# A change to a kernel

A Trainium2 kernel in Tile. Each change is traced through the code before it is run; then its result is given, and at the end why.

## The reference

~~~python
import numpy as np
import jax
import jax.numpy as jnp
def _softmax(x, axis=-1):
    return jax.nn.softmax(x, axis=axis)
def _gelu(x):
    return jax.nn.gelu(x, approximate=True)
def _silu(x):
    return jax.nn.silu(x)
def _sigmoid(x):
    return jax.nn.sigmoid(x)
def _layernorm(x, axis=-1, eps=1e-05):
    m = jnp.mean(x, axis=axis, keepdims=True)
    v = jnp.var(x, axis=axis, keepdims=True)
    return (x - m) / jnp.sqrt(v + eps)
def _scatter_add(tgt, idx, src, axis=0):
    return tgt.at[idx].add(src)
def _segment_sum(src, seg, n):
    return jax.ops.segment_sum(src, seg, n)
kernel_name = 'mk_gnn_preln_d2_gnn_r8_32da44'
def setup_inputs(seed: int=0):
    np.random.seed(seed)
    _w = jnp.asarray
    def _rec_inputs():
        import jax
        import jax.numpy as jnp
        _gk = jax.random.key(seed)
        x = -0.000202 + 1 * jax.random.normal(jax.random.fold_in(_gk, 1), (6250, 64), jnp.float32)
        src = jax.random.randint(jax.random.fold_in(_gk, 2), (200000,), 0, 6250, jnp.int32)
        dst = jax.random.randint(jax.random.fold_in(_gk, 3), (200000,), 0, 6250, jnp.int32)
        _o = jnp.argsort(dst, stable=True)
        src = src[_o]
        dst = dst[_o]
        edge_attr_64 = -8.16379e-05 + 0.999858 * jax.random.normal(jax.random.fold_in(_gk, 12), (200000, 64), jnp.float32)
        return (x, src, dst, edge_attr_64)
    x, src, dst, edge_attr_64 = _rec_inputs()
    def _L0_gnn_setup():
        import jax, jax.numpy as jnp
        import numpy as np
        N_NODES = 12500
        N_EDGES = 150000
        D = 64
        key = jax.random.key(seed)
        k1, k2, k3 = jax.random.split(key, 3)
        x = jax.random.normal(k1, (N_NODES, D), dtype=jnp.float32)
        edge_index = jax.random.randint(k2, (2, N_EDGES), 0, N_NODES, dtype=jnp.int64)
        W = jax.random.normal(k3, (D, D), dtype=jnp.float32) / np.sqrt(D)
        b = jnp.zeros((D,), dtype=jnp.float32)
        return {'x': x, 'edge_index': edge_index, 'W': W, 'b': b}
    _L0_gnn_all = _L0_gnn_setup()
    _L0_gnn_in = {k: v for k, v in _L0_gnn_all.items() if k in ('W', 'b')}
    del _L0_gnn_all
    def _L1_gnn_setup():
        import jax, jax.numpy as jnp
        import numpy as np
        N_NODES = 12500
        N_EDGES = 200000
        D = 64
        def _mlp(x, W1, b1, W2, b2):
            return jnp.dot(jax.nn.relu(jnp.dot(x, W1) + b1), W2) + b2
        key = jax.random.key(seed)
        ks = jax.random.split(key, 12)
        s = lambda fan_in: 1.0 / np.sqrt(fan_in)
        return {'node_x': jax.random.normal(ks[0], (N_NODES, D), jnp.float32), 'edge_x': jax.random.normal(ks[1], (N_EDGES, D), jnp.float32), 'sources': jax.random.randint(ks[2], (N_EDGES,), 0, N_NODES), 'targets': jax.random.randint(ks[3], (N_EDGES,), 0, N_NODES), 'msg_W1': jax.random.normal(ks[4], (3 * D, D), jnp.float32) * s(3 * D), 'msg_b1': jnp.zeros((D,), jnp.float32), 'msg_W2': jax.random.normal(ks[5], (D, D), jnp.float32) * s(D), 'msg_b2': jnp.zeros((D,), jnp.float32), 'upd_W1': jax.random.normal(ks[6], (2 * D, D), jnp.float32) * s(2 * D), 'upd_b1': jnp.zeros((D,), jnp.float32), 'upd_W2': jax.random.normal(ks[7], (D, D), jnp.float32) * s(D), 'upd_b2': jnp.zeros((D,), jnp.float32)}
    _L1_gnn_all = _L1_gnn_setup()
    _L1_gnn_in = {k: v for k, v in _L1_gnn_all.items() if k in ('msg_W1', 'msg_b1', 'msg_W2', 'msg_b2', 'upd_W1', 'upd_b1', 'upd_W2', 'upd_b2')}
    del _L1_gnn_all
    return {'x': x, 'src': src, 'dst': dst, 'edge_attr_64': edge_attr_64, 'L0_gnn_W': _L0_gnn_in['W'], 'L0_gnn_b': _L0_gnn_in['b'], 'L1_gnn_msg_W1': _L1_gnn_in['msg_W1'], 'L1_gnn_msg_b1': _L1_gnn_in['msg_b1'], 'L1_gnn_msg_W2': _L1_gnn_in['msg_W2'], 'L1_gnn_msg_b2': _L1_gnn_in['msg_b2'], 'L1_gnn_upd_W1': _L1_gnn_in['upd_W1'], 'L1_gnn_upd_b1': _L1_gnn_in['upd_b1'], 'L1_gnn_upd_W2': _L1_gnn_in['upd_W2'], 'L1_gnn_upd_b2': _L1_gnn_in['upd_b2']}
def reference(x, src, dst, edge_attr_64, L0_gnn_W, L0_gnn_b, L1_gnn_msg_W1, L1_gnn_msg_b1, L1_gnn_msg_W2, L1_gnn_msg_b2, L1_gnn_upd_W1, L1_gnn_upd_b1, L1_gnn_upd_W2, L1_gnn_upd_b2):
    import jax
    import jax.numpy as jnp
    def _L0_gnn_ref(x, edge_index, W, b):
        import jax, jax.numpy as jnp
        import numpy as np
        N_NODES = 12500
        N_EDGES = 150000
        D = 64
        n = x.shape[0]
        row, col = (edge_index[0], edge_index[1])
        ones = jnp.ones((edge_index.shape[1],), dtype=x.dtype)
        deg = jax.ops.segment_sum(ones, col, num_segments=n) + 1.0
        dis = jax.lax.rsqrt(deg)
        h = x @ W
        norm = dis[row] * dis[col]
        msg = h[row] * norm[:, None]
        agg = jax.ops.segment_sum(msg, col, num_segments=n)
        agg = agg + h * (dis * dis)[:, None]
        out = agg + b
        return x + jax.nn.gelu(out, approximate=False)
    def _L1_gnn_ref(node_x, edge_x, sources, targets, msg_W1, msg_b1, msg_W2, msg_b2, upd_W1, upd_b1, upd_W2, upd_b2):
        import jax, jax.numpy as jnp
        import numpy as np
        N_NODES = 12500
        N_EDGES = 200000
        D = 64
        def _mlp(x, W1, b1, W2, b2):
            return jnp.dot(jax.nn.relu(jnp.dot(x, W1) + b1), W2) + b2
        num_nodes = node_x.shape[0]
        source_x = jnp.take(node_x, sources, axis=0)
        target_x = jnp.take(node_x, targets, axis=0)
        message_in = jnp.concatenate((source_x, target_x, edge_x), axis=1)
        message_x = _mlp(message_in, msg_W1, msg_b1, msg_W2, msg_b2)
        agg = jax.ops.segment_sum(message_x, targets, num_segments=num_nodes)
        update_in = jnp.concatenate((agg, node_x), axis=1)
        return _mlp(update_in, upd_W1, upd_b1, upd_W2, upd_b2)
    edge_index = jnp.stack([src, dst])
    h = jnp.maximum(_layernorm(x, axis=-1), 0.0)
    x = x + _L0_gnn_ref(h, edge_index, L0_gnn_W, L0_gnn_b)
    h = jnp.maximum(_layernorm(x, axis=-1), 0.0)
    x = x + _L1_gnn_ref(h, edge_attr_64, src, dst, L1_gnn_msg_W1, L1_gnn_msg_b1, L1_gnn_msg_W2, L1_gnn_msg_b2, L1_gnn_upd_W1, L1_gnn_upd_b1, L1_gnn_upd_W2, L1_gnn_upd_b2)
    return x
_drawn_inputs = setup_inputs
def setup_inputs(seed=0):
    import zlib
    import numpy as np
    out = dict(_drawn_inputs(seed))
    spreads = {'L0_gnn_b': (0.0, 0.522),
     'L1_gnn_msg_b1': (0.0, 0.1),
     'L1_gnn_msg_b2': (0.0, 0.1),
     'L1_gnn_upd_b1': (0.0, 0.8),
     'L1_gnn_upd_b2': (0.0, 0.606)}
    factors = {}
    for name, (base, spread) in spreads.items():
        noise = np.random.default_rng([zlib.crc32(name.encode()), seed]).standard_normal(out[name].shape)
        drawn = base * np.exp(spread * noise) if base else spread * noise
        out[name] = jnp.asarray(drawn.astype(out[name].dtype))
    for name, factor in factors.items():
        out[name] = (out[name] * factor).astype(out[name].dtype)
    return out
~~~

## The kernel

This version passes the check below. Parts that the changes do not touch are left out, as marked.

~~~python
from contextlib import ExitStack
import concourse.bass as bass
import concourse.tile as tile
from concourse import bass_isa, mybir
from concourse.bass import ds
from concourse.masks import make_identity
from concourse._compat import with_exitstack
F32 = mybir.dt.float32
# ... lines 9 to 14 stand in the diff
PSUM = bass.MemoryType.PSUM
DRAM = bass.MemoryType.DRAM
DVE = mybir.EngineType.DVE
P = 128
# ... lines 19 to 25 stand in the diff
SJ = 28
SE = P * SJ
CAP = 120
RW_ = 72
@with_exitstack
def kernel_body(
    ctx: ExitStack,
    tc: tile.TileContext,
    x: bass.AP,
    src: bass.AP,
    dst: bass.AP,
    edge_attr: bass.AP,
    w0: bass.AP,
    b0: bass.AP,
    mw1: bass.AP,
    mb1: bass.AP,
    mw2: bass.AP,
    mb2: bass.AP,
    uw1: bass.AP,
    ub1: bass.AP,
    uw2: bass.AP,
    ub2: bass.AP,
    out: bass.AP,
):
    nc = tc.nc
    N, D = x.shape
    (E,) = src.shape
    NQ = N // P
    LAST = N - NQ * P
    Q = NQ + 1
    NP = (Q + 1) * P
    C = -(-E // CE)
    TAIL = E - CE
    DONE = ((C - 1) * CE - TAIL) // J
    assert 0 < LAST < P and E > CE and ((C - 1) * CE - TAIL) % J == 0
    EB = NS * SE
    CD = -(-(E - EB) // CE)
    DDONE = (EB + (CD - 1) * CE - TAIL) // J
    assert EB < TAIL and (EB + (CD - 1) * CE - TAIL) % J == 0
    assert RP * RB * RI == E
    NB = -(-(Q * P // G) // P)
    PW = P // (2 * G)
    KA, KB = Q * G, Q * 2 * G
    EPS = 1e-5
    NG = 7
    STEPS = NG + 2
    groups = [(q, min(4, Q - q)) for q in range(0, Q, 4)]
    def reach(e):
        return e * N // E - 48
    order, least_of = [], {}
    taken = ended = 0
    for i in range(1, CD + 1):
        order.append("chunk")
        while taken * CD < NS * STEPS * i:
            order.append("step")
            taken += 1
        s = taken // STEPS
        while ended < len(groups):
            top = sum(groups[ended]) * P
            if i < CD and reach(min(EB + i * CE, TAIL)) < top or s < NS and reach(s * SE) < top:
                break
            if i < CD:
                least_of[NS + i] = top
            if s < NS:
                least_of[s] = top
            order.append("end")
            ended += 1
    order += ["end"] * (len(groups) - ended)
    const = ctx.enter_context(tc.tile_pool(name="const", bufs=1))
    dram = ctx.enter_context(tc.tile_pool(name="dram", bufs=1, space=DRAM))
    def edges(v, c0, c1, e0=0):
        return v[e0 + c0 * CE : e0 + c1 * CE].rearrange("(c p j) -> p c j", p=P, j=J)
    def tail(v):
# ... lines 99 to 104 stand in the diff
    nc.sync.dma_start(dstr, dst.rearrange("(p b i) -> p b i", b=RB, i=RI))
    xs = const.tile([P, Q, D], F32, name="xs")
    nc.vector.memset(xs[:, NQ:, :], 0.0)
    nc.scalar.dma_start(xs[:, :NQ, :], x[: NQ * P].rearrange("(q p) d -> p q d", p=P))
    nc.scalar.dma_start(xs[:LAST, NQ, :], x[NQ * P :])
    w0_sb = const.tile([D, D], F32, name="w0_sb")
    nc.sync.dma_start(w0_sb, w0)
    b0_sb = const.tile([P, D], F32, name="b0_sb")
    nc.sync.dma_start(b0_sb, b0[None, :].to_broadcast([P, D]))
    w1a = const.tile([D, D], F32, name="w1a")
    nc.sync.dma_start(w1a, mw1[:D])
    srcd = const.tile([P, CD, J], I32, name="srcd")
    nc.scalar.dma_start(srcd[:, : CD - 1, :], edges(src, 0, CD - 1, EB))
    nc.scalar.dma_start(srcd[:, CD - 1, :], tail(src))
    def with_bias(name, w, b):
        t = const.tile([D + 1, D], F32, name=name)
# ... lines 121 to 138 left out
    iota = const.tile([P, P], F32, name="iota")
    nc.gpsimd.iota(iota, pattern=[[1, P]], base=0, channel_multiplier=0,
                   allow_small_or_imprecise_dtypes=True)
    iota_h = const.tile([P, P], BF16, name="iota_h")
    nc.vector.tensor_copy(iota_h, iota)
# ... lines 144 to 146 left out
    nc.gpsimd.iota(iota_k, pattern=[[1, KB]], base=1, channel_multiplier=0,
# ... lines 148 to 150 left out
    ones = const.tile([P, P], F32, name="ones")
    nc.vector.memset(ones, 1.0)
    w2u = const.tile([D + 1, D], F32, name="w2u")
    with tc.tile_pool(name="wu", bufs=1) as pool, tc.tile_pool(name="wu_ps", bufs=1, space=PSUM) as psum:
# ... lines 155 to 161 left out
    def layernorm_relu(pool, v, h, n):
        mean = pool.tile([P, n], F32, name="mean")
        nc.vector.tensor_reduce(mean, v, AX.X, ALU.add)
        nc.vector.tensor_scalar(mean, mean, 1.0 / D, None, op0=ALU.mult)
        xc = pool.tile([P, n, D], F32, name="xc")
        nc.vector.tensor_tensor(xc, v, mean[:, :, None].to_broadcast([P, n, D]), ALU.subtract)
        nc.scalar.activation(h, xc, AF.Square)
        var = pool.tile([P, n], F32, name="var")
        nc.vector.tensor_reduce(var, h, AX.X, ALU.add)
        std = pool.tile([P, n], F32, name="std")
        nc.scalar.activation(std, var, AF.Sqrt, bias=eps_sb, scale=1.0 / D)
        rstd = pool.tile([P, n], F32, name="rstd")
        nc.vector.reciprocal(rstd, std)
        nc.vector.scalar_tensor_tensor(h, xc, 0.0, rstd[:, :, None].to_broadcast([P, n, D]),
                                       op0=ALU.max, op1=ALU.mult)
    def bank(psum, bufs=3):
        return psum.tile([P, 512], F32, name="bank", bufs=bufs)
    def feature_major(psum, h, q0, n, bufs=3):
        for i, (q, k) in enumerate(blocks(4, n)):
# ... lines 181 to 186 left out
    def blocks(step, end=Q):
        return [(q, min(step, end - q)) for q in range(0, end, step)]
    xh = kp.tile([P, Q, D], F32, name="xh")
    dis = const.tile([P, Q], F32, name="dis")
    x1 = xs
    hT = const.tile([D + 1, NP], F32, name="hT")
# ... lines 193 to 197 left out
    zero = kp.tile([P, 7 * RW_], F32, name="zero")
# ... lines 199 to 207 left out
    def set_dis(pool, pdeg):
        deg = pool.tile([P, Q], F32, name="deg1")
        nc.vector.tensor_scalar(deg, pdeg, 1.0, None, op0=ALU.add)
        nc.scalar.activation(deg, deg, AF.Sqrt)
        nc.vector.reciprocal(dis, deg)
    def set_gs(psum, gs):
        for q, n in blocks(8):
# ... lines 215 to 218 left out
            nc.vector.tensor_tensor(gs[:, q : q + n, :], ph[:, :n, :],
                                    dis[:, q : q + n, None].to_broadcast([P, n, D]), ALU.mult)
    def node_steps(pool, psum, t, q0, n):
        s = slice(q0, q0 + n)
        nc.vector.tensor_mul(t, t, dis[:, s, None].to_broadcast([P, n, D]))
        nc.vector.tensor_add(t, t, b0_sb[:, None, :].to_broadcast([P, n, D]))
# ... lines 225 to 231 left out
        nc.vector.tensor_reduce(mean, v, AX.X, ALU.add)
        nc.vector.tensor_scalar(mean, mean, 1.0 / D, None, op0=ALU.mult)
        xc = pool.tile([P, 7, D], F32, name="xc")[:, :n]
        nc.vector.tensor_tensor(xc, v, mean[:, :, None].to_broadcast([P, n, D]), ALU.subtract)
# ... lines 236 to 239 left out
        nc.vector.tensor_reduce(var, h, AX.X, ALU.add)
        yield "act"
        std = pool.tile([P, 7], F32, name="std")[:, :n]
        nc.scalar.activation(std, var, AF.Sqrt, bias=eps_sb, scale=1.0 / D)
# ... lines 244 to 246 left out
        nc.vector.scalar_tensor_tensor(h, xc, 0.0, rstd[:, :, None].to_broadcast([P, n, D]),
                                       op0=ALU.max, op1=ALU.mult)
        for q, k in blocks(4, n):
# ... lines 250 to 252 left out
                nc.tensor.transpose(pt[:, i, :], h[:, q + i, :], ident)
            yield "act"
            nc.scalar.copy(hT[:D, (q0 + q) * P : (q0 + q + k) * P],
                           pt[:, :k, :].rearrange("d q p -> d (q p)"))
        yield "pe"
        pn = bank(psum)[:, : n * D].rearrange("p (q d) -> p q d", d=D)
        for i in range(n):
            nc.tensor.matmul(pn[:, i, :], hT[:D, (q0 + i) * P : (q0 + i + 1) * P], w1a,
                             start=True, stop=True)
        yield "act"
        a = pool.tile([P, 7, D], F32, name="a1")[:, :n]
        nc.scalar.copy(a, pn)
        nc.sync.dma_start(table1[q0 * P : (q0 + n) * P, :].rearrange("(q p) d -> p q d", p=P), a)
    key_a = kp.tile([P, NB * P], F32, name="key_a")
    key_b = kp.tile([P, NB * P // 2], F32, name="key_b")
    KS = 8
# ... lines 269 to 274 stand in the diff
    with tc.tile_pool(name="tb", bufs=1) as tb:
        ti = tb.tile([P, 4], I32, name="ti")
        nc.gpsimd.iota(ti[:, :1], pattern=[[0, 1]], base=0, channel_multiplier=1)
        nc.vector.tensor_scalar(ti[:, 1:2], ti[:, :1], KS - 1, None, op0=ALU.bitwise_and)
        nc.vector.tensor_scalar(ti[:, 2:3], ti[:, :1], 3, None, op0=ALU.arith_shift_right)
        tf = tb.tile([P, 3], F32, name="tf")
        nc.vector.tensor_copy(tf[:, :2], ti[:, 1:3])
        nc.vector.tensor_scalar(tf[:, 2:], tf[:, :1], float(KS - 1), None, op0=ALU.is_equal)
        num = tb.tile([P, P], I32, name="num")
        nc.gpsimd.iota(num, pattern=[[1, P]], base=0, channel_multiplier=0)
        nbit = tb.tile([P, KS, P], I32, name="nbit")
        for k in range(KS - 1):
            nc.vector.tensor_scalar(nbit[:, k, :], num, k, 1, op0=ALU.arith_shift_right,
                                    op1=ALU.bitwise_and)
        nc.vector.tensor_tensor(nbit[:, KS - 1, :], num, ti[:, 1:2].to_broadcast([P, P]),
                                ALU.arith_shift_right)
        nc.vector.tensor_scalar(nbit[:, KS - 1, :], nbit[:, KS - 1, :], 1, None,
                                op0=ALU.bitwise_and)
        own = tb.tile([P, 2, P], F32, name="own")
        nc.vector.tensor_reduce(own[:, 0, :], nbit[:, : KS - 1, :].rearrange("p k n -> p n k"),
                                AX.X, ALU.add)
        nc.vector.tensor_scalar(own[:, 0, :], own[:, 0, :], -2.0, float(KS + 1), op0=ALU.mult,
                                op1=ALU.add)
# ... lines 298 to 422 stand in the diff
            nc.gpsimd.memset(t[:, :, KS - 1, :], 1.0)
# ... lines 424 to 444 stand in the diff
                    for to, c in ((e * P, slice(0, P)), (2 * P + e * (GS - P), slice(P, GS))):
                        nc.sync.dma_start(
                            bits_d[b0_ + j].rearrange("w i k s -> (w i) k s")[:, :, to : to + c.stop - c.start],
                            lo[e::2, j, :, c])
            ka = oh.tile([P, 2, P], F32, name="ka", bufs=2)
            nc.vector.scalar_tensor_tensor(ka[:, :n], hi[:, :n, :P], float(G), d4[:, :n, :P],
                                           op0=ALU.mult, op1=ALU.add)
            kb = oh.tile([P, 2, GS - P], F32, name="kb", bufs=2)
            nc.vector.scalar_tensor_tensor(kb[:, :n], hi[:, :n, P:], float(2 * G), d4[:, :n, P:],
                                           op0=ALU.mult, op1=ALU.add)
            nc.vector.tensor_scalar(kb[:, :n], kb[:, :n], odd, None, op0=ALU.add)
            kt = oh.tile([P, 2, 2, P], F16, name="kt", bufs=2)
            nc.vector.scalar_tensor_tensor(kt[:, 0, :n], ka[:, :n], 1.0, ok[:, :n, :P],
                                           op0=ALU.add, op1=ALU.mult)
            for i in range(2):
                c = slice(i * (GS - P), (i + 1) * (GS - P))
                nc.vector.scalar_tensor_tensor(kt[:, 1, :n, c], kb[:, :n], 1.0, ok[:, :n, P:],
                                               op0=ALU.add, op1=ALU.mult)
            for i, to in enumerate((key_a, key_b)):
                pk = psum.tile([P, 2, P], F16, name="pk")
                for j in range(n):
                    nc.tensor.transpose(pk[:, j, :], kt[:, i, j, :], ident_h)
                if i < 1:
                    nc.vector.tensor_copy(to[:, b0_ * P : (b0_ + n) * P],
                                          pk[:, :n].rearrange("p b g -> p (b g)"))
                else:
                    pkv = pk[:, :n].rearrange("p b (g two) -> p (b g) two", two=2)
                    c = slice(b0_ * P // 2, (b0_ + n) * P // 2)
# ... lines 473 to 485 stand in the diff
    at_i = const.tile([1, NS + CD], I32, name="at_i")
    more_i = const.tile([1, 1], I32, name="more_i")
    nc.vector.memset(more_i, 1)
    flag = kp.tile([P, NS + 1], F32, name="flag")
    bits = kp.tile([P, NS, SJ, 2], I32, name="bits")
    hib = kp.tile([P, NS, SJ], BF16, name="hib")
    with tc.tile_pool(name="win", bufs=1) as win, \
         tc.tile_pool(name="win_ps", bufs=1, space=PSUM) as psum:
        dstd = win.tile([P, CD, J], I32, name="dstd")
        nc.sync.dma_start(dstd[:, : CD - 1, :], edges(dst, 0, CD - 1, EB))
        nc.sync.dma_start(dstd[:, CD - 1, :], tail(dst))
        dstb = win.tile([P, NS, SJ], I32, name="dstb")
        srcb = win.tile([P, NS, SJ], I32, name="srcb")
        nc.sync.dma_start(dstb, dst[:EB].rearrange("(s p j) -> p s j", p=P, j=SJ))
        nc.scalar.dma_start(srcb, src[:EB].rearrange("(s p j) -> p s j", p=P, j=SJ))
# ... lines 501 to 508 left out
        base = win.tile([P, NS + CD], F32, name="base")
        nc.vector.tensor_copy(base, pbase)
        nc.vector.tensor_scalar(at_i, base[:1], float(NP - P), 0.0, op0=ALU.min, op1=ALU.max)
        off = win.tile([P, CD, J], F32, name="off")
        nc.vector.tensor_tensor(off, dstd, base[:, NS:, None].to_broadcast([P, CD, J]), ALU.subtract)
        offb = win.tile([P, NS, SJ], F32, name="offb")
        nc.vector.tensor_tensor(offb, dstb, base[:, :NS, None].to_broadcast([P, NS, SJ]),
                                ALU.subtract)
        first = off[:, :, 0:1].to_broadcast([P, CD, J])
        last = off[:, :, J - 1 : J].to_broadcast([P, CD, J])
        nc.vector.tensor_tensor(sel, off, first, ALU.not_equal)
# ... lines 520 to 525 left out
        for i, top_ in least_of.items():
            nc.gpsimd.memset(want[:, i : i + 1], float(top_))
        nc.vector.tensor_tensor(want, base, want, ALU.is_lt)
        nc.vector.tensor_reduce(more[:, 5:], want, AX.X, ALU.max)
        nc.vector.tensor_reduce(more[:, 4:5], third.rearrange("p c j -> p (c j)"), AX.X, ALU.max)
        for i, v in enumerate((off.rearrange("p c j -> p (c j)"),
                               offb.rearrange("p s j -> p (s j)"))):
            nc.vector.tensor_reduce(more[:, i : i + 1], v, AX.X, ALU.max)
            nc.vector.tensor_reduce(more[:, 2 + i : 3 + i], v, AX.X, ALU.min)
        nc.vector.tensor_scalar(more[:, :2], more[:, :2], float(P), None, op0=ALU.is_ge)
        nc.vector.tensor_scalar(more[:, 2:4], more[:, 2:4], 0.0, None, op0=ALU.is_lt)
        nc.vector.tensor_reduce(flag[:, NS:], more, AX.X, ALU.max)
        nc.vector.tensor_reduce(nsel, sel, AX.X, ALU.add)
# ... lines 539 to 542 left out
        nc.vector.tensor_scalar(bits[:, :, :, 0], srcb, P - 1, None, op0=ALU.bitwise_and)
        nc.vector.tensor_scalar(srcb, srcb, 7, None, op0=ALU.arith_shift_right)
        nc.vector.tensor_copy(hib, srcb)
    class General:
        def __init__(self, pool):
            self.dsti = pool.tile([P, C, J], I32, name="dsti", bufs=1)
            self.srci = pool.tile([P, C, J], I32, name="srci", bufs=1)
            nc.sync.dma_start(self.dsti[:, : C - 1, :], edges(dst, 0, C - 1))
            nc.sync.dma_start(self.dsti[:, C - 1, :], tail(dst))
            nc.scalar.dma_start(self.srci[:, : C - 1, :], edges(src, 0, C - 1))
            nc.scalar.dma_start(self.srci[:, C - 1, :], tail(src))
            self.dstf = pool.tile([P, C, J], F32, name="dstf", bufs=1)
            self.rel = pool.tile([P, C, J], F32, name="rel", bufs=1)
            self.at = pool.tile([P, C], F32, name="at", bufs=1)
            self.at_i = pool.tile([1, C], I32, name="at_ig", bufs=1)
            with tc.tile_pool(name="gw", bufs=1) as win:
# ... lines 559 to 561 left out
                nc.vector.tensor_reduce(least, self.dstf, AX.X, ALU.min, negate=True)
                nc.vector.tensor_reduce(most, self.dstf, AX.X, ALU.max)
# ... lines 564 to 567 left out
                nc.vector.tensor_scalar(self.at, nleast, -1.0, None, op0=ALU.mult)
                span = win.tile([P, C], F32, name="span")
                nc.vector.tensor_add(span, amost, nleast)
                widest = win.tile([1, 1], I32, name="widest")
                nc.vector.tensor_reduce(widest, span[:1], AX.X, ALU.max)
                quot = win.tile([1, 1], I32, name="quot")
                nc.vector.tensor_scalar(quot, widest, 7, None, op0=ALU.arith_shift_right)
                passes_sb = pool.tile([1, 1], I32, name="passes_sb", bufs=1)
                nc.vector.tensor_scalar(passes_sb, quot, 1.0, None, op0=ALU.add)
            nc.vector.memset(self.dsti[:DONE, C - 1, :], -1)
            nc.vector.memset(self.dstf[:DONE, C - 1, :], -1.0)
            self.passes = nc.values_load(
                passes_sb[0:1, 0:1], min_val=1, max_val=NP // P + 1,
                skip_runtime_bounds_check_because="it is a span of node numbers / 128 + 1")
        def windows(self):
            nc.vector.tensor_tensor(self.rel, self.dstf,
                                    self.at[:, :, None].to_broadcast([P, C, J]), ALU.subtract)
            nc.vector.tensor_scalar(self.at_i, self.at[:1], float(NP - P), 0.0, op0=ALU.min,
                                    op1=ALU.max)
        def next_windows(self):
            nc.vector.tensor_scalar(self.at, self.at, float(P), None, op0=ALU.add)
    def window_of(at_i, c):
        return nc.values_load(at_i[0:1, c : c + 1], engines=[DVE], min_val=0, max_val=NP - P,
                              skip_runtime_bounds_check_because="it is clamped to this range")
    def one_hot(pool, c, rel):
        m = pool.tile([P, J, P], F32, name="m", bufs=3)
        for j in range(J):
            nc.vector.tensor_scalar(m[:, j, :], iota, rel[:, c, j : j + 1], None, op0=ALU.is_equal)
        return m
    def gather(pool, c, srci, table, bufs=4):
        g = pool.tile([P, J, D], F32, name="g", bufs=bufs)
        for j in range(J):
            nc.gpsimd.indirect_dma_start(
                out=g[:, j, :], out_offset=None, in_=table[:, :],
                in_offset=bass.IndirectOffsetOnAxis(ap=srci[:, c, j : j + 1], axis=0))
        return g
    def section_events(pool, psum, at, pace, placed):
        qs = pool.tile([P, Q, SJ], BF16, name="qs", bufs=1)
        nc.vector.tensor_copy(qs, iota_h[:, :Q, None].to_broadcast([P, Q, SJ]))
# ... lines 607 to 609 left out
        shift = pool.tile([P, 7], I32, name="shift", bufs=1)
        nc.gpsimd.iota(shift, pattern=[[1, 7]], base=0, channel_multiplier=0)
        spare = pool.tile([P, SJ], F32, name="spare", bufs=1)
        nc.gpsimd.iota(spare, pattern=[[P, SJ]], base=CAP * Q, channel_multiplier=1,
                       allow_small_or_imprecise_dtypes=True)
        class Section:
# ... lines 616 to 619 left out
            def mark(self):
                self.has = pool.tile([P, Q, SJ + 1], BF16, name="has", bufs=1)
                nc.vector.tensor_tensor(self.has[:, :, 1:],
                                        hib[:, self.s, None, :].to_broadcast([P, Q, SJ]), qs,
                                        ALU.is_equal)
# ... lines 625 to 631 left out
            def scan(self):
                self.upto = pool.tile([P, Q, SJ + 1], BF16, name="upto", bufs=1)
                nc.vector.tensor_tensor_scan(self.upto.rearrange("p q j -> p (q j)"),
                                             run.rearrange("p q j -> p (q j)"),
                                             self.has.rearrange("p q j -> p (q j)"), 0.0,
                                             op0=ALU.mult, op1=ALU.add)
            def place(self):
                s, upto = self.s, self.upto
                nc.vector.tensor_mul(upto[:, :, 1:], upto[:, :, 1:], self.has[:, :, 1:])
                place = pool.tile([P, SJ], F32, name="place")
                nc.vector.tensor_reduce(place, upto[:, :, 1:].rearrange("p q j -> p j q"), AX.X,
                                        ALU.add)
                nc.vector.tensor_reduce(flag[:, s : s + 1], place, AX.X, ALU.max)
                nc.vector.scalar_tensor_tensor(place, place, float(Q), hib[:, s], op0=ALU.mult,
                                               op1=ALU.add)
# ... lines 647 to 661 left out
            def load(self, j0, n):
                own = edge_attr[self.s * SE : (self.s + 1) * SE].rearrange("(p j) d -> p j d", j=SJ)
# ... lines 664 to 681 left out
            def put(self, j0, n):
                nc.scalar.copy(self.rows[:, j0 : j0 + n, :D], self.py[:, :n])
                for j in range(j0, j0 + n):
                    put = nc.gpsimd.indirect_dma_start(
                        out=sorted_[self.s][:, :], in_=self.rows[:, j, :], in_offset=None,
                        out_offset=bass.IndirectOffsetOnAxis(ap=self.to[:, j : j + 1], axis=0)).ins
# ... lines 688 to 709 left out
    with tc.If(is_bad < 1) as branch:
        with tc.tile_pool(name="cw", bufs=2) as cw, tc.tile_pool(name="cn", bufs=1) as cn, \
             tc.tile_pool(name="c_ps", bufs=2, space=PSUM) as psum:
# ... lines 713 to 725 left out
            def count(n, i, a, ol):
                w, q = divmod(n, NQD)
                pc = psum.tile([P, 2, 512], F32, name="pc")
                for u in range(2):
                    pr = w * PW + q * QP + i + u
                    for e in range(3):
                        key, col, m, name = ((key_a, 2 * pr + e, KA, "cka") if e < 2 else
                                             (key_b, pr, KB, "ckb"))
                        ok = cw.tile([P, m], BF16, name=name, bufs=12 if e < 2 else 6)
# ... lines 735 to 775 left out
            def at(n, engine, f):
# ... lines 777 to 830 left out
            over = cn.tile([P, NS + 1], F32, name="over")
# ... lines 832 to 837 left out
    with branch.Else():
        with tc.tile_pool(name="gen", bufs=1) as gen:
# ... lines 840 to 843 left out
            with tc.tile_pool(name="gen_oh", bufs=3) as oh, \
                 tc.tile_pool(name="gen_ps", bufs=2, space=PSUM) as psum:
                ti = oh.tile([P, C, J], I32, name="ti", bufs=1)
                hi = oh.tile([P, C, J], F32, name="hi", bufs=1)
# ... lines 848 to 852 left out
                pdeg = psum.tile([P, Q], F32, name="pdeg", bufs=1)
                for c in range(C):
                    ol = oh.tile([P, J, P], BF16, name="ol")
                    oq = oh.tile([P, J, Q], BF16, name="oq")
# ... lines 857 to 871 left out
            with tc.tile_pool(name="e0", bufs=1) as pool, \
                 tc.tile_pool(name="e0_ps", bufs=3, space=PSUM) as psum:
# ... lines 874 to 885 left out
            with tc.tile_pool(name="mid", bufs=2) as mid, \
                 tc.tile_pool(name="mid_ps", bufs=2, space=PSUM) as psum:
# ... lines 888 to 928 left out
    with tc.If(is_more < 1) as rows:
        with tc.tile_pool(name="r1", bufs=2) as pool, \
             tc.tile_pool(name="r1_ps", bufs=1, space=PSUM) as psum:
# ... lines 932 to 1024 left out
            def set_code():
                with tc.tile_pool(name="cd", bufs=1) as cd:
# ... lines 1027 to 1060 left out
            def sections():
# ... lines 1062 to 1064 left out
                for s in range(NS):
# ... lines 1066 to 1089 left out
                    for k in range(NG):
                        if s + 1 < NS:
                            load(s + 1, after, k)
                        oh = pool.tile([P, 2, NG, CAP], BF16, name="oh")
                        for t in range(2):
                            for g, n in ((0, 4), (4, 3)):
# ... lines 1096 to 1100 left out
                                nc.scalar.activation(oh[:, t, g : g + n, :], pl[:, :n], AF.Relu,
                                                     bias=six)
# ... lines 1103 to 1143 left out
    with rows.Else():
# ... lines 1145 to 1147 left out
        with tc.tile_pool(name="e1", bufs=2) as pool, \
             tc.tile_pool(name="e1_ps", bufs=1, space=PSUM) as psum:
# ... lines 1150 to 1210 left out
        with tc.tile_pool(name="end", bufs=2) as pool, \
             tc.tile_pool(name="end_ps", bufs=4, space=PSUM) as psum:
# ... lines 1213 to 1218 left out
def kernel(**inputs):
# ... lines 1220 to 1226 left out
    for name in _INS:
        a = _np.ascontiguousarray(inputs[name])
        arrays[f"in_{name}_dram"] = a
        args.append(nc.dram_tensor(f"in_{name}_dram", a.shape, _mybir.dt.from_np(a.dtype), kind="ExternalInput").ap())
    for i, (shape, dtype) in enumerate(_OUTS):
        dt = _mybir.dt.from_np(_np.dtype(dtype))
        args.append(nc.dram_tensor(f"out_{i}_dram", shape, dt, kind="ExternalOutput").ap())
# ... lines 1234 to 1238 left out
~~~

## The check

Each version is built for the chip and then run in the instruction-level simulator with its race detector on. The run must end, and the outputs must be finite and agree with the reference within bounds. A version can fail by a data race, a semaphore race, a deadlock, NaN or inf, wrong values, a read of memory that it has not written, or a refusal by the build. The simulator fills memory that was never written with NaN and refuses most reads of bytes that still belong to an earlier tile. Tile gives a tile its slot at its first write; tiles of one tag take their slots in the order in which the code first writes them, while other ready work may be reordered; a deadlock over slots is found when the kernel is built.

## Change 1, to the kernel above

~~~diff
--- before.py
+++ after.py
@@ -9,6 +9,7 @@
 BF16 = mybir.dt.bfloat16
 F16 = mybir.dt.float16
 I32 = mybir.dt.int32
+I16 = mybir.dt.int16
 AF = mybir.ActivationFunctionType
 ALU = mybir.AluOpType
 AX = mybir.AxisListType
@@ -19,7 +20,6 @@
 J = 8
 CE = P * J
 RP, RB, RI = 125, 16, 100
-RW = 7
 G = 4
 GS = 192
 NS = 22
@@ -99,6 +99,8 @@
         return v[TAIL:E].rearrange("(p j) -> p j", j=J)
     keep = tc.tile_pool(name="keep", bufs=1)
     kp = keep.__enter__()
+    group_pool = tc.tile_pool(name="groups", bufs=1)
+    gp = group_pool.__enter__()
     count_pool = tc.tile_pool(name="cnt", bufs=1)
     cp = count_pool.__enter__()
     dstr = cp.tile([RP, RB, RI], I32, name="dstr")
@@ -269,6 +271,7 @@
     CS = 2 * GS
     bits_d = [dram.tile([4, PW, KS, CS], BF16, name=f"bits{b}") for b in range(NB)]
     table = kp.tile([P, PW, P], BF16, name="table")
+    quarter = gp.tile([P, 4], F32, name="quarter")
     hs = kp.tile([P, Q, 3, D], BF16, name="hs")
     bad_i = kp.tile([1, 1], I32, name="bad_i")
     upper_b = kp.tile([P, P], BF16, name="upper_b")
@@ -298,125 +301,146 @@
         nc.vector.tensor_scalar(own[:, 0, :], own[:, 0, :], tf[:, 2:], None, op0=ALU.mult)
         nc.vector.tensor_scalar(own[:, 1, :], nbit[:, KS - 1, :], 4.0, -2.0, op0=ALU.mult,
                                 op1=ALU.add)
+        part_of = tb.tile([P, 1], I32, name="part_of")
+        nc.vector.tensor_scalar(part_of, ti[:, 1:2], -1.0, 127.0, op0=ALU.mult, op1=ALU.add)
+        nc.vector.tensor_scalar(part_of, part_of, 23, None, op0=ALU.logical_shift_left)
+        nc.vector.tensor_scalar(own[:, 1, :], own[:, 1, :], part_of.bitcast(F32), None, op0=ALU.mult)
         nc.vector.tensor_add(own[:, 0, :], own[:, 0, :], own[:, 1, :])
         pair = tb.tile([P, PW], F32, name="pair")
         nc.vector.tensor_scalar(pair, iota[:, :PW], tf[:, 1:2], None, op0=ALU.is_equal)
         nc.vector.tensor_tensor(table, own[:, :1, :].to_broadcast([P, PW, P]),
                                 pair[:, :, None].to_broadcast([P, PW, P]), ALU.mult)
-    degs = kp.tile([P, Q], F32, name="degs")
-    miss = kp.tile([P, 2], F32, name="miss")
-    with tc.tile_pool(name="oh", bufs=3) as oh, tc.tile_pool(name="d_ps", bufs=1, space=PSUM) as psum:
-        rel = cp.tile([P, RB, RI], BF16, name="rel")
-        nc.vector.memset(rel, -1.0)
-        basef = cp.tile([P, RB], F32, name="basef")
-        nc.vector.memset(basef, float(NP))
-        nc.vector.tensor_copy(basef[:RP], dstr[:, :, 0])
-        relf = cp.tile([RP, RB, RI], F32, name="relf")
-        nc.vector.tensor_tensor(relf, dstr, basef[:RP, :, None].to_broadcast([RP, RB, RI]),
-                                ALU.subtract)
-        nc.vector.tensor_scalar(rel[:RP], relf, -1.0, float(RW), op0=ALU.max, op1=ALU.min)
-        cnt = cp.tile([P, RW, RB], F32, name="cnt")
-        for k in range(RW):
-            eq = oh.tile([P, RB, RI], BF16, name="eq")
-            nc.vector.tensor_scalar(eq, rel, float(k), None, op0=ALU.is_equal)
-            half = oh.tile([P, RB, RI // 2], BF16, name="half")
-            nc.vector.tensor_add(half, eq[:, :, : RI // 2], eq[:, :, RI // 2 :])
-            nc.vector.tensor_reduce(cnt[:, k, :], half, AX.X, ALU.add)
-        nodei = cp.tile([P, RW, RB], I32, name="nodei")
-        for k in range(RW):
-            nc.vector.tensor_scalar(nodei[:, k], basef, float(k), None, op0=ALU.add)
-        ti = cp.tile([P, RW, RB], I32, name="ti")
-        nhi = cp.tile([P, RW, RB], F32, name="nhi")
-        nlo = cp.tile([P, RW, RB], F32, name="nlo")
-        nc.vector.tensor_scalar(ti, nodei, 7, None, op0=ALU.arith_shift_right)
-        nc.vector.tensor_copy(nhi, ti)
-        nc.vector.tensor_scalar(ti, nodei, P - 1, None, op0=ALU.bitwise_and)
-        nc.vector.tensor_copy(nlo, ti)
-        pdeg = psum.tile([P, Q], F32, name="pdeg")
-        n_items = RW * RB
-        for c in range(n_items):
-            k, b = divmod(c, RB)
-            ol = oh.tile([P, P], BF16, name="ol")
-            oq = oh.tile([P, Q], BF16, name="oq")
-            nc.vector.tensor_scalar(ol, iota_h, nlo[:, k, b : b + 1], None, op0=ALU.is_equal)
-            nc.vector.tensor_scalar(oq, iota_h[:, :Q], nhi[:, k, b : b + 1], cnt[:, k, b : b + 1],
-                                    op0=ALU.is_equal, op1=ALU.mult)
-            nc.tensor.matmul(pdeg, ol, oq, start=(c == 0), stop=(c == n_items - 1))
-        nc.vector.tensor_copy(degs, pdeg)
-        out_of = cp.tile([P, 2], F32, name="out_of")
-        nc.vector.memset(out_of, 0.0)
-        flat = relf.rearrange("p b i -> p (b i)")
-        nc.vector.tensor_reduce(out_of[:RP, :1], flat, AX.X, ALU.max)
-        nc.vector.tensor_reduce(out_of[:RP, 1:], flat, AX.X, ALU.min)
-        nc.vector.tensor_scalar(out_of[:, :1], out_of[:, :1], float(RW), None, op0=ALU.is_ge)
-        nc.vector.tensor_scalar(out_of[:, 1:], out_of[:, 1:], 0.0, None, op0=ALU.is_lt)
-        nc.vector.tensor_add(miss[:, 1:], out_of[:, :1], out_of[:, 1:])
+    gstart = gp.tile([P, NB], I32, name="gstart")
+    gsrc = gp.tile([P, NB, GS], I32, name="gsrc")
+    gdst = gp.tile([P, NB, GS], I32, name="gdst")
+    gbase = gp.tile([P, NB], F32, name="gbase")
+    with tc.tile_pool(name="oh", bufs=2) as oh, tc.tile_pool(name="d_ps", bufs=1, space=PSUM) as psum:
+        part_i = cp.tile([P, 4], I32, name="part_i")
+        nc.gpsimd.iota(part_i[:, :1], pattern=[[0, 1]], base=0, channel_multiplier=1)
+        nc.vector.tensor_scalar(part_i[:, 1:2], part_i[:, :1], 31, None, op0=ALU.bitwise_and)
+        nc.vector.tensor_scalar(part_i[:, 2:3], part_i[:, :1], 5, None, op0=ALU.arith_shift_right)
+        part = cp.tile([P, 3], F32, name="part")
+        nc.vector.tensor_copy(part, part_i[:, :3])
+        gb_i = cp.tile([P, NB], I32, name="gb_i")
+        nc.gpsimd.iota(gb_i, pattern=[[G * P, NB]], base=0, channel_multiplier=G)
+        nc.vector.tensor_copy(gbase, gb_i)
+        nc.vector.tensor_scalar(quarter, iota[:, :4], part[:, 2:3], None, op0=ALU.is_equal)
+        low_i = cp.tile([P, P], I32, name="low_i")
+        nc.gpsimd.iota(low_i, pattern=[[1, P]], base=0, channel_multiplier=0)
+        nc.vector.tensor_scalar(low_i, low_i, 31, None, op0=ALU.bitwise_and)
+        low = cp.tile([P, P], BF16, name="low")
+        nc.vector.tensor_copy(low, low_i)
+        ones_b = cp.tile([P, P], BF16, name="ones_b")
+        nc.gpsimd.memset(ones_b, 1.0)
+        fi = cp.tile([RP, 2, RB], I32, name="fi")
+        nc.vector.tensor_scalar(fi[:, 0], dstr[:, :, 0], 2, 31, op0=ALU.arith_shift_right,
+                                op1=ALU.bitwise_and)
+        nc.vector.tensor_scalar(fi[:, 1], dstr[:, :, 0], 7, None, op0=ALU.arith_shift_right)
+        ff = cp.tile([RP, 2, RB], F32, name="ff")
+        nc.vector.tensor_copy(ff, fi)
+        QB = 4 * NB
+        pc1 = psum.tile([P, QB], F32, name="pc1")
+        for b in range(RB):
+            under = oh.tile([RP, P], BF16, name="under", bufs=4)
+            nc.vector.tensor_scalar(under, low[:RP], ff[:, 0, b : b + 1], None, op0=ALU.is_gt)
+            at_q = oh.tile([RP, QB], BF16, name="at_q", bufs=4)
+            nc.vector.tensor_scalar(at_q, iota_h[:RP, :QB], ff[:, 1, b : b + 1], None,
+                                    op0=ALU.is_equal)
+            over_q = oh.tile([RP, QB], BF16, name="over_q", bufs=4)
+            nc.vector.tensor_scalar(over_q, iota_h[:RP, :QB], ff[:, 1, b : b + 1], None,
+                                    op0=ALU.is_gt)
+            nc.tensor.matmul(pc1, under, at_q, start=(b == 0), stop=False)
+            nc.tensor.matmul(pc1, ones_b[:RP], over_q, start=False, stop=(b == RB - 1))
+        c1 = cp.tile([P, NB, 4], F32, name="c1")
+        nc.vector.tensor_tensor(c1, pc1.rearrange("p (b j) -> p b j", j=4),
+                                quarter[:, None, :].to_broadcast([P, NB, 4]), ALU.mult)
+        at = cp.tile([P, NB], F32, name="at_run")
+        nc.vector.tensor_reduce(at, c1, AX.X, ALU.add)
+        nc.vector.tensor_scalar(at, at, float(RI), -float(RI), op0=ALU.mult, op1=ALU.add)
+        nc.vector.tensor_scalar(at, at, 0.0, None, op0=ALU.max)
+        at_i_ = cp.tile([P, NB], I32, name="at_run_i")
+        nc.vector.tensor_copy(at_i_, at)
+        run1 = cp.tile([P, NB, RI], I32, name="run1")
+        fewer = cp.tile([P, NB], F32, name="fewer")
+        for b in range(NB):
+            nc.gpsimd.indirect_dma_start(
+                out=run1[:, b, :], out_offset=None, in_=dst[:, None],
+                in_offset=bass.IndirectOffsetOnAxis(ap=at_i_[:, b : b + 1], axis=0))
+        for b0_, n in blocks(3, NB):
+            s = slice(b0_, b0_ + n)
+            lt = oh.tile([P, 3, RI], F32, name="lt", bufs=2)
+            nc.vector.tensor_tensor(lt[:, :n], run1[:, s],
+                                    gbase[:, s, None].to_broadcast([P, n, RI]), ALU.is_lt)
+            nc.vector.tensor_reduce(fewer[:, s], lt[:, :n], AX.X, ALU.add)
+            nc.vector.tensor_add(fewer[:, s], fewer[:, s], at[:, s])
+            nc.vector.tensor_scalar(gstart[:, s], fewer[:, s], float(E - GS), None, op0=ALU.min)
+        for g, v in ((gdst, dst), (gsrc, src)):
+            for b in range(NB):
+                nc.gpsimd.indirect_dma_start(
+                    out=g[:, b, :], out_offset=None, in_=v[:, None],
+                    in_offset=bass.IndirectOffsetOnAxis(ap=gstart[:, b : b + 1], axis=0))
     count_pool.__exit__(None, None, None)
     with tc.tile_pool(name="pre", bufs=1) as pre, tc.tile_pool(name="oh", bufs=2) as oh, \
          tc.tile_pool(name="pre_ps", bufs=1, space=PSUM) as psum:
-        set_dis(pre, degs)
         upper = pre.tile([P, P], F32, name="upper")
         nc.gpsimd.affine_select(out=upper, in_=ones, pattern=[[1, P]], base=0,
                                 channel_multiplier=-1, compare_op=ALU.is_gt, fill=0.0)
         nc.vector.tensor_copy(upper_b, upper)
-        pst = psum.tile([P, Q], F32, name="pst", bufs=1)
-        nc.tensor.matmul(pst, upper, degs, start=True, stop=True)
-        pto = psum.tile([P, Q], F32, name="pto", bufs=1)
-        nc.tensor.matmul(pto, ones, degs, start=True, stop=True)
-        tot = pre.tile([P, Q], F32, name="tot")
-        nc.vector.tensor_copy(tot, pto)
-        upto = pre.tile([P, Q], F32, name="upto")
-        nc.vector.tensor_tensor_scan(upto, ones[:, :Q], tot, 0.0, op0=ALU.mult, op1=ALU.add)
-        start = pre.tile([P, 4 * NB], F32, name="start")
-        nc.vector.memset(start, float(E))
-        nc.vector.tensor_sub(start[:, :Q], upto, tot)
-        nc.vector.tensor_add(start[:, :Q], start[:, :Q], pst)
-        dpad = pre.tile([P, 4 * NB], F32, name="dpad")
-        nc.vector.memset(dpad, 0.0)
-        nc.vector.tensor_copy(dpad[:, :Q], degs)
-        pick = pre.tile([P, 2, P // G], F32, name="pick")
-        nc.gpsimd.affine_select(out=pick[:, 0], in_=ones[:, : P // G], pattern=[[-G, P // G]],
-                                base=0, channel_multiplier=1, compare_op=ALU.is_equal, fill=0.0)
-        nc.gpsimd.affine_select(out=pick[:, 1], in_=ones[:, : P // G], pattern=[[-G, P // G]],
-                                base=0, channel_multiplier=1, compare_op=ALU.is_ge, fill=0.0)
-        nc.gpsimd.affine_select(out=pick[:, 1], in_=pick[:, 1], pattern=[[G, P // G]],
-                                base=G, channel_multiplier=-1, compare_op=ALU.is_gt, fill=0.0)
-        pgr = psum.tile([P, 2, NB], F32, name="pgr", bufs=1)
-        for r in range(4):
-            rs = slice(32 * r, 32 * r + 32)
-            nc.tensor.matmul(pgr[rs, 0, :], pick[:, 0], start[:, r :: 4], start=True, stop=True)
-            nc.tensor.matmul(pgr[rs, 1, :], pick[:, 1], dpad[:, r :: 4], start=True, stop=True)
-        gstart = pre.tile([P, NB], I32, name="gstart")
-        nc.vector.tensor_scalar(gstart, pgr[:, 0, :], float(E - GS), None, op0=ALU.min)
-        gcount = pre.tile([P, NB], F32, name="gcount")
-        nc.vector.tensor_copy(gcount, pgr[:, 1, :])
-        gsrc = pre.tile([P, NB, GS], I32, name="gsrc")
-        gdst = pre.tile([P, NB, GS], I32, name="gdst")
-        for b in range(NB):
-            for g, v in ((gdst, dst), (gsrc, src)):
-                nc.gpsimd.indirect_dma_start(
-                    out=g[:, b, :], out_offset=None, in_=v[:, None],
-                    in_offset=bass.IndirectOffsetOnAxis(ap=gstart[:, b : b + 1], axis=0))
+        place_i = pre.tile([P, 1], I32, name="place_i")
+        nc.gpsimd.iota(place_i, pattern=[[0, 1]], base=0, channel_multiplier=G)
+        nc.vector.tensor_scalar(place_i, place_i, P - 1, None, op0=ALU.bitwise_and)
+        place = pre.tile([P, G], F32, name="place")
+        for k in range(G):
+            nc.vector.tensor_scalar(place[:, k : k + 1], place_i, float(k), None, op0=ALU.add)
+        pick = pre.tile([P, G, P], F32, name="pick")
+        for k in range(G):
+            nc.vector.tensor_scalar(pick[:, k], iota, place[:, k : k + 1], None, op0=ALU.is_equal)
         h0 = pre.tile([P, Q, D], F32, name="h0")
         layernorm_relu(pre, xs, h0, Q)
         nc.gpsimd.tensor_add(xh, xs, h0)
         feature_major(psum, h0, 0, Q, bufs=1)
         gs = pre.tile([P, Q, D], F32, name="gs")
+        excess = pre.tile([P, NB, G + 2], F32, name="excess")
+        nc.vector.memset(excess[:, :, G + 1], 0.0)
+        less = pre.tile([P, G + 1], F32, name="less")
+        for k in range(G + 1):
+            nc.vector.memset(less[:, k : k + 1], 1.0 - k)
+        d4s = []
+        for b0_, n in blocks(2, NB):
+            s = slice(b0_, b0_ + n)
+            d4 = pre.tile([P, 2, GS], F32, name=f"d4{b0_}")
+            d4s.append(d4)
+            nc.vector.tensor_tensor(d4[:, :n], gdst[:, s], gbase[:, s, None].to_broadcast([P, n, GS]),
+                                    ALU.subtract)
+            nc.vector.tensor_scalar(d4[:, :n], d4[:, :n], -1.0, float(G), op0=ALU.max, op1=ALU.min)
+            for j in range(n):
+                for k in range(G + 1):
+                    over = oh.tile([P, GS], BF16, name="over")
+                    nc.scalar.activation(over, d4[:, j], AF.Relu, bias=less[:, k : k + 1],
+                                         accum_out=excess[:, b0_ + j, k : k + 1])
+        cnt = pre.tile([P, G, NB], F32, name="cnt")
+        first = pre.tile([P, NB, G + 1], F32, name="first")
+        nc.vector.tensor_sub(first, excess[:, :, : G + 1], excess[:, :, 1:])
+        nc.vector.tensor_sub(cnt.rearrange("p k b -> p b k"), first[:, :, :G], first[:, :, 1:])
+        spread = pre.tile([P, G, NB, 4], F32, name="spread")
+        nc.vector.tensor_tensor(spread, cnt[:, :, :, None].to_broadcast([P, G, NB, 4]),
+                                quarter[:, None, None, :].to_broadcast([P, G, NB, 4]), ALU.mult)
+        pdeg = psum.tile([P, 4 * NB], F32, name="pdeg", bufs=1)
+        for k in range(G):
+            nc.tensor.matmul(pdeg, pick[:, k], spread[:, k].rearrange("p b j -> p (b j)"),
+                             start=(k == 0), stop=(k == G - 1))
+        set_dis(pre, pdeg[:, :Q])
         set_gs(psum, gs)
         rest = pre.tile([P, Q, D], F32, name="xc")
         nc.scalar.copy(hs[:, :, 0, :], gs)
         nc.vector.tensor_sub(rest, gs, hs[:, :, 0, :])
         nc.scalar.copy(hs[:, :, 1, :], rest)
         nc.vector.tensor_sub(hs[:, :, 2, :], rest, hs[:, :, 1, :])
-        gbase_i = pre.tile([P, NB], I32, name="gbase_i")
-        nc.gpsimd.iota(gbase_i, pattern=[[G * P, NB]], base=0, channel_multiplier=G)
-        gbase = pre.tile([P, NB], F32, name="gbase")
-        nc.vector.tensor_copy(gbase, gbase_i)
         odd_i = pre.tile([P, 1], I32, name="odd_i")
-        nc.vector.tensor_scalar(odd_i, gbase_i[:, :1], G, None, op0=ALU.bitwise_and)
+        nc.gpsimd.iota(odd_i, pattern=[[0, 1]], base=0, channel_multiplier=G)
+        nc.vector.tensor_scalar(odd_i, odd_i, G, None, op0=ALU.bitwise_and)
         odd = pre.tile([P, 1], F32, name="odd")
         nc.vector.tensor_copy(odd, odd_i)
-        found = pre.tile([P, NB], F32, name="found")
         lows = []
         for i in range(2):
             t = pre.tile([P, 2, KS, GS], BF16, name=f"lows{i}")
@@ -424,21 +448,21 @@
             lows.append(t)
         for b0_, n in blocks(2, NB):
             s = slice(b0_, b0_ + n)
-            d4 = oh.tile([P, 2, GS], F32, name="d4", bufs=2)
-            nc.vector.tensor_tensor(d4[:, :n], gdst[:, s], gbase[:, s, None].to_broadcast([P, n, GS]),
-                                    ALU.subtract)
+            d4 = d4s[b0_ // 2]
             ok = oh.tile([P, 2, GS], F32, name="ok", bufs=2)
             nc.vector.tensor_scalar(ok[:, :n], d4[:, :n], 0.0, None, op0=ALU.is_ge)
             nc.vector.scalar_tensor_tensor(ok[:, :n], d4[:, :n], float(G), ok[:, :n],
                                            op0=ALU.is_lt, op1=ALU.mult)
-            nc.vector.tensor_reduce(found[:, s], ok[:, :n], AX.X, ALU.add)
-            hi = oh.tile([P, 2, GS], I32, name="hi", bufs=2)
+            hi = oh.tile([P, 2, GS], I32, name="hi", bufs=1)
             nc.vector.tensor_scalar(hi[:, :n], gsrc[:, s], 7, None, op0=ALU.arith_shift_right)
+            low = oh.tile([P, 2, GS], I16, name="low", bufs=2)
+            nc.vector.tensor_scalar(low[:, :n], gsrc.bitcast(I16)[:, s, ::2], P - 1, None,
+                                    op0=ALU.bitwise_and)
             lo = lows[b0_ // 2 % 2]
-            li = oh.tile([P, 2, KS - 1, GS], I32, name="li", bufs=1)
+            li = oh.tile([P, 2, KS - 1, GS], I16, name="li", bufs=1)
             for k in range(KS - 1):
-                nc.vector.tensor_scalar(li[:, :n, k, :], gsrc[:, s], k, 1,
-                                        op0=ALU.arith_shift_right, op1=ALU.bitwise_and)
+                nc.vector.tensor_scalar(li[:, :n, k, :], low[:, :n], 1 << k, None,
+                                        op0=ALU.bitwise_and)
             nc.scalar.copy(lo[:, :n, : KS - 1, :], li[:, :n])
             for j in range(n):
                 for e in range(2):
@@ -473,13 +497,12 @@
                     for e in range(2):
                         r = slice(64 * e, 64 * e + 64)
                         nc.vector.tensor_copy(to[r, c], pkv[r, :, e])
-        nc.vector.tensor_sub(found, gcount, found)
-        nc.vector.tensor_reduce(miss[:, :1], found, AX.X, ALU.add)
-        pbad = psum.tile([1, 2], F32, name="pst", bufs=1)
+        miss = pre.tile([P, 1], F32, name="miss")
+        nc.vector.tensor_reduce(miss, cnt.rearrange("p k b -> p (k b)"), AX.X, ALU.add)
+        pbad = psum.tile([1, 1], F32, name="pbad", bufs=1)
         nc.tensor.matmul(pbad, ones[:, :1], miss, start=True, stop=True)
-        bad = pre.tile([1, 1], F32, name="bad")
-        nc.vector.tensor_reduce(bad, pbad, AX.X, ALU.add)
-        nc.vector.tensor_scalar(bad_i, bad, 0.0, None, op0=ALU.is_gt)
+        nc.vector.tensor_scalar(bad_i, pbad, float(E), None, op0=ALU.is_lt)
+    group_pool.__exit__(None, None, None)
     sel = const.tile([P, CD, J], F32, name="sel")
     nsel = const.tile([P, CD], F32, name="nsel")
     ends = const.tile([P, 2, CD], F32, name="ends")
~~~

### Trace

1. The diff, in order.
 - `I16` is added and `RW` removed.
 - Pool `groups` (`gp`) opens between `keep` and `cnt`. It holds `quarter`, `gstart`, `gsrc`, `gdst`, `gbase`.
 - In the `tb` block, `part_of` is built and `own[:, 1, :]` is multiplied by it before it enters `table`.
 - The run/one-hot degree count is replaced by a search: `pc1`, `at_run`, `run1`, `fewer`, `gstart`, then 26 gathers.
 - In `pre`, degrees come from Relu sums (`excess`, `first`, `cnt`, `spread`, PSUM `pdeg`). Tiles `d4{b0_}` replace the rotating `d4`.
 - The bit rows become `low & (1 << k)` in int16.
 - The bad test becomes `sum(cnt) < E` through `pbad`. `groups` is closed after `pre`.

2. Constants: N = 6250, NQ = 48, Q = 49. NB = ceil(1568/128) = 13, PW = 16, QB = 52, KS = 8. `groups` is entered before `cnt` and left after it and after `pre`, so the nesting stays a stack. `gp` tiles are read in `pre`, before the exit.

3. `table`: the new lines give `part_of = (127 - k) << 23` with k = `p & 7`. `part_of` is int32, and the shift works on raw bits. Bitcast to fp32 this is 2^-k. For k = 0: 1.0; k = 3: 0.125; k = 6: 1/64; k = 7: 1/128. `part_of` is written before the multiply reads it. The consumer side now stores bit k as 0 or 2^k, since `li` is `low & (1 << k)`. For k = 0..6 the product (4n_k - 2) * 2^-k * 2^k * b_k equals the old one exactly, and the powers of two are exact in bf16.

4. Does the scale also suit row k = 7? That row multiplies `nc.gpsimd.memset(t[:, :, KS - 1, :], 1.0)`, which the change leaves at 1.0. For k = 7, `nbit[:, 7, :] = num >> 7 & 1 = 0` for all num < 128, so `own[:, 1]` is 4*0 - 2 = -2. `own[:, 0]` is (-2*pop(n) + 9) there, and zero for k < 7. Before the change the sum was 7 - 2*pop(n). After it, `own[:, 1]` is -2/128 = -0.015625 and the sum is 8.984375 - 2*pop(n). `float(KS + 1)` stays 9, so nothing compensates for the lost -2.

5. The product for one edge: an equal pair n = b gives 2*pop(n) from the seven bit rows. The old total was 7, and each differing bit lowered it by 2, to 5 or less. With n = b = 0 the new total is 8.984375, stored in bf16 (step 1/16 above 8) as 9. With n = 0, b = 1 it is 9 - 2 = 7. With n = b = 127 the last row is 8.984375 - 14 = -5.015625, stored as about -5.03 or -5, and the total is about 9. Every equal pair rises by about 2.

6. What reads the product? The printed reader of such a code is `nc.scalar.activation(oh[:, t, g : g + n, :], pl[:, :n], AF.Relu, bias=six)`, a one-hot by Relu. The old coding (7 for equal, at most 5 otherwise) fits a threshold at 6. The matmul on `table` and the definition of `six` are in left-out lines, but the diff does not touch them. An unchanged threshold at 6 gives 3 for an equal pair and about 1 for each of seven neighbours one bit away, where it gave 1 and 0. `hs` rows of wrong nodes would then enter the layer-0 aggregate.

7. The search: `pc1[m, q]` counts runs whose first group lies below (q, m % 32). `under` times `at_q` covers equal q and `over_q` covers smaller q. Only b = 0 has start=True and the last matmul has stop=True, so it is one group in one bank. `quarter` picks q = 4b + p//32. For p = 0, b = 0: count 0, -100 clamped to 0. For p = 127, b = 12: count 2000, at = 199900, and 199900 + 100 = E, so the read is in bounds. There `fewer` is 200000, clamped to 199808, and +192 ends at E. A count c puts the group start in run c-1 or at its end, and `fewer` reaches 100 in the latter case. The starts are right.

8. Degrees: d is clamped to [-1, 4]. `excess_k = sum relu(d + 1 - k)` for k = 0..4, and column 5 is memset to 0. The difference of neighbours is the number with d >= k: d = 4, k = 4 gives 1 - 0 = 1, and d = -1, k = 0 gives 0. `cnt_k` is the number at k. Column 4 is written by the k = 4 trip, so all columns have writers. Sums stay at or below 960.

9. `pick[p, k, m]` is m == 4*(p % 32) + k. `pdeg[m, 4b + j]` takes the one partition with p//32 = j. It is [128, 52] fp32, 208 bytes, in one bank. `set_dis` reads `pdeg[:, :49]`. The degrees agree with the old ones.

10. Bad test: sum(cnt) is 200000 when no group exceeds 192 edges (mean 128, deviation about 11). This is exact in fp32, so `bad_i` is 0 and the branch whose key and bit tables were just built is taken. A wrong table would therefore not be bypassed.

11. Operands: `gsrc.bitcast(I16)[:, s, ::2]` takes the low halves, and node numbers below 6250 keep their low seven bits there. GpSimd touches no PSUM in the new lines. `tensor_scalar` on `pbad` has one PSUM input. The PSUM pool `pre_ps` loses `pst`, `pto`, `pgr` and gains `pdeg`, `pbad`. The seven `d4` tiles take 10,752 bytes per partition against 3,072 before. The total cannot be formed from the printed lines. Waits for tile accesses are generated by Tile, the removed block included.

12. Weighing: the search, the counts and the flag hold. The constant row of `table` is scaled by 1/128 although its partner row stays 1.0, which shifts every match score by nearly 2 on every schedule. Everything stays finite. The forecast is a run that ends with wrong values; the remaining doubt is the left-out reader of `table`.

Verdict before the run: it gives wrong values (chance of passing: 7 in 100).

### Result

The version gave wrong values.

~~~text
output 0 (6250, 64): relative error 6.167e-01 (under 2e-2 is asked for); farthest at (4730, 13): 41.44901657104492 for 0.933444082736969
~~~

## Trying a fix

Step 4 of the trace names the fault: the constant row's -2 becomes -2/128 while `float(KS + 1)` and its stored partner 1.0 stay. The relative error 6.167e-01, with 41.449 against 0.933 at (4730, 13), is likely the match scores of step 5 admitting wrong nodes.

~~~diff
--- before.py
+++ after.py
@@ -297,5 +297,5 @@
         nc.vector.tensor_reduce(own[:, 0, :], nbit[:, : KS - 1, :].rearrange("p k n -> p n k"),
                                 AX.X, ALU.add)
-        nc.vector.tensor_scalar(own[:, 0, :], own[:, 0, :], -2.0, float(KS + 1), op0=ALU.mult,
+        nc.vector.tensor_scalar(own[:, 0, :], own[:, 0, :], -2.0, KS - 1 + 2.0 / P, op0=ALU.mult,
                                 op1=ALU.add)
         nc.vector.tensor_scalar(own[:, 0, :], own[:, 0, :], tf[:, 2:], None, op0=ALU.mult)
~~~

The constant row becomes 7.015625 - 2*pop(n) - 0.015625, exactly 7 - 2*pop(n) in fp32 and in bf16, against the stored 1.0. The seven bit rows already cancel their powers of two. Equal numbers again score 7 and others at most 5. No tile, space or wait changes. The remaining risk is a left-out reader of `table` or the bit rows that expects unscaled rows, or a second fault in the degrees that the first hid. Chance of passing: 88 in 100.

The patched version passed the check.

The run confirms that restoring the constant row's value cures the fault, with no order added and nothing of the change given up; the patched version was not run on a chip. That the unpatched scores admitted wrong nodes stays a guess at left-out lines. The term `2.0 / P` equals the scaled -2 only because P is 128, that is 2 ** (KS - 1), so it must be mended if `KS` changes.

## Why change 1 failed

A scale put into one factor of a product has to be taken out of its partner, row by row, and an offset fitted to the unscaled value has to be refitted. The rule follows from the code's own arithmetic. Before the change the row held 9 - 2 = 7 for an empty number, against a partner of 1.0. A chip would be harmed too, because the error is in the arithmetic (not run).

The trace in hindsight. Step 4 decided it, and step 5's scores recount correctly. Step 12 says too broadly that the constant row is scaled by 1/128: only its -2 is, while the part 9 - 2*pop(n) is not, as step 4 has it. Step 6 rested on left-out lines: the quoted `oh` activation with `bias=six` stands in `sections()`, and nothing printed ties it to `table`, whose matmul is not shown. Its figures of 3 and 1 are therefore likely, not shown. The pass of the patched version, which differs in one constant, shows that this row's value was the fault. On the check's inputs it also bears out the search, counts, degrees and flag of steps 7 to 10, and settles the space that step 11 left open.

To carry over. When a scale is moved from a data operand into a coefficient table, check each row against its partner, above all a constant row whose partner stays 1.0, and recompute any offset that had absorbed that row's old value.
